# A change to a kernel

A Trainium2 kernel in raw Bass. Each change is traced through the code before it is run; then its result is given, and at the end why.

## The inputs

The reference program's inputs, by name, type and shape:

~~~text
x: float32 [64, 128, 256]
adj: float32 [64, 128, 128]
L0_gnn_Wq: float32 [256, 256]
L0_gnn_bq: float32 [256]
L0_gnn_Wk: float32 [256, 256]
L0_gnn_bk: float32 [256]
L0_gnn_Wv: float32 [256, 256]
L0_gnn_bv: float32 [256]
L0_gnn_Wo: float32 [256, 256]
L0_gnn_bo: float32 [256]
L0_gnn_g1: float32 [256]
L0_gnn_b1: float32 [256]
L0_gnn_g2: float32 [256]
L0_gnn_b2: float32 [256]
L0_gnn_Wf1: float32 [256, 1024]
L0_gnn_bf1: float32 [1024]
L0_gnn_Wf2: float32 [1024, 256]
L0_gnn_bf2: float32 [256]
L1_gnn_W1: float32 [256, 256]
L1_gnn_a_src1: float32 [8, 32]
L1_gnn_a_dst1: float32 [8, 32]
L1_gnn_g1: float32 [256]
L1_gnn_b1: float32 [256]
L1_gnn_W2: float32 [256, 256]
L1_gnn_a_src2: float32 [1, 256]
L1_gnn_a_dst2: float32 [1, 256]
L1_gnn_g2: float32 [256]
L1_gnn_b2: float32 [256]
~~~

## The kernel

This version passes the check below. Parts that the changes do not touch are left out, as marked.

~~~python
from contextlib import ExitStack
import concourse.bass as bass
from concourse import mybir
F32 = mybir.dt.float32
F32R = mybir.dt.float32r
ALU = mybir.AluOpType
ACT = mybir.ActivationFunctionType
AX = mybir.AxisListType.X
P = 128
D = 256
KT = D // P
G = 4
W4 = G * P
# ... lines 14 to 16 left out
FF = 4 * D
# ... lines 18 to 23 left out
RATIO_LIMIT = 5.5e34
FACTOR_LIMIT = 6.4e17
def wait_for(eng, sem, value):
    if isinstance(value, int) and value <= 0:
        return
    eng.wait_ge(sem, value)
def build(nc, x, adj, wq, bq, wk, bk, wv, bv, wo, bo, g1, b1, g2, b2, wf1, bf1, wf2, bf2,
          w1, as1, ad1, lg1, lb1, w2, as2, ad2, lg2, lb2, out):
# ... lines 32 to 37 stand in the diff
            return ctx.enter_context(nc.sbuf_tensor(name, shape, dt))
        def sem(name):
            return ctx.enter_context(nc.semaphore(name))
        def psum(name):
            return ctx.enter_context(nc.psum_tensor(name, [P, 512], F32))
        base_of_x = (nc.sbuf_base + 31) // 32 * 32
        x_all = sb("x_all", [P, NG * D])
        adj_in = [sb(f"adj_in{r}", [P, G, P]) for r in range(2)]
        ident = sb("ident", [P, P])
# ... lines 47 to 68 left out
        row_cap = sb("row_cap", [P, 1])
        half_row = sb("half_row", [P, 2])
        exp_bias = sb("exp_bias", [P, 1])
        st = sb("st", [P, G, 6])
        mv = sb("mv", [P, G, 2])
        ve = sb("ve", [P, G])
        rstd = sb("rstd", [P, G])
        neg_mr = sb("neg_mr", [P, G])
# ... lines 77 to 83 stand in the diff
            at = [base]
            def alloc(name, shape, dt=F32):
                t = nc.alloc_sbuf_tensor_at(name, shape, dt, offset=at[0])
                n = 4
                for d in shape[1:]:
                    n *= d
                at[0] += (n + 31) // 32 * 32
                assert at[0] <= limit, name
                return t
            return alloc
        o = overlay(base_of_x + 10 * G * D * 4, base_of_x + NG * D * 4)
        stage = {"wq": o("s_wq", [P, KT, D]), "wk": o("s_wk", [P, KT, D]), "wv": o("s_wv", [P, KT, D]),
                 "wo": wo_sb, "wf1": o("s_wf1", [P, KT, FF]), "wf2": o("s_wf2", [P, FT, D])}
        bv_col = o("bv_col", [P, KT])
        o = overlay(base_of_x + 6 * G * D * 4, base_of_x + 10 * G * D * 4)
        scaled = {"wf1": o("wf1_g", [P, KT, FF])}
        o = overlay(base_of_region, base_of_region + REGION)
        q_sb = [o(f"q{r}", [P, 2, W4]) for r in range(2)]
# ... lines 102 to 107 stand in the diff
        att_t = o("att_t", [P, D])
        nmx = o("nmx", [P, 2 * H])
        rsum = o("rsum", [P, H])
        rinv = o("rinv", [P, H])
        bv_wide = o("bv_wide", [P, KT, P])
        o = overlay(base_of_region, base_of_region + REGION)
        gh = o("gh", [P, FT, W4], F32R)
        gl = o("gl", [P, FT, W4], F32R)
        gf = [o(f"gf{r}", [P, W4]) for r in range(2)]
# ... lines 117 to 127 left out
        gt_all = overlay(at_wf1, at_wf1 + 4 * KT * FF * 4)("gt_all", [P, NG * P])
# ... lines 129 to 138 left out
        o = overlay(base_of_region, base_of_region + REGION)
        o_sb = [o(f"o_sb{r}", [P, G, H * HA]) for r in range(2)]
        pp = [o(f"pp{r}", [P, G, P]) for r in range(H)]
# ... lines 142 to 147 left out
        row_e = o("row_e", [P, W4])
        row_c = [o(f"row_c{r}", [P, W4]) for r in range(2)]
        inv = [o(f"inv{r}", [P, W4]) for r in range(2)]
        crec = o("crec", [P, G, H])
        xhd = [xh, o("xh2", [P, KT, W4], F32R)]
        xld = [xl, o("xl2", [P, KT, W4], F32R)]
        CA, CB, CC, CD = 0, NC, 2 * NC, 3 * NC
        F = [psum("F0"), psum("F1")]
# ... lines 156 to 158 left out
        ROWS_PS = F[1]
# ... lines 160 to 163 left out
        w_qkv, w_out, w_ff, w_l1, w_cols, w_late = (sem(n) for n in ("w_qkv", "w_out", "w_ff", "w_l1", "w_cols", "w_late"))
        s_ident = sem("s_ident")
        setup_dve = sem("setup_dve")
        setup_pe = sem("setup_pe")
        setup_act = sem("setup_act")
        setup_pool = sem("setup_pool")
        s_clear = sem("s_clear")
        x_in = [sem("x_in0"), sem("x_in1")]
        adj_ld = [sem("adj_ld0"), sem("adj_ld1")]
        ln_st, ln_mv, ln_ve, ln_rs, ln_xn, ln_t, ln_xh, ln_xl = (
            sem(n) for n in ("ln_st", "ln_mv", "ln_ve", "ln_rs", "ln_xn", "ln_t", "ln_xh", "ln_xl"))
# ... lines 175 to 180 stand in the diff
            sem(n) for n in ("a_l", "a_nm", "a_e", "a_tt", "a_pt", "a_o", "a_rs", "a_ri", "a_att", "a_at", "a_ac",
                             "a_wo", "a_x"))
        a_xb = sem("a_xb")
        b_xb = sem("b_xb")
        c_xb, d_xb = sem("c_xb"), sem("d_xb")
        b_h, b_gh, b_gl, b_o, b_x = (sem(n) for n in ("b_h", "b_gh", "b_gl", "b_o", "b_x"))
        c_gt, c_st_done, c_bq, c_h, c_hb, c_one = (
            sem(n) for n in ("c_gt", "c_st_done", "c_bq", "c_h", "c_hb", "c_one"))
        c_pp, c_o, c_ev, c_rec, c_att, c_x = (sem(n) for n in ("c_pp", "c_o", "c_ev", "c_rec", "c_att", "c_x"))
        r_mn, r_far, r_sh, r_e, r_c, r_t, r_q = (sem(n) for n in ("r_mn", "r_far", "r_sh", "r_e", "r_c", "r_t", "r_q"))
        r_inv = [sem("r_inv0"), sem("r_inv1")]
        d_clear = sem("d_clear")
        d_h, d_hc, d_sd, d_t, d_mx, d_tb, d_ex, d_cp = (
            sem(n) for n in ("d_h", "d_hc", "d_sd", "d_t", "d_mx", "d_tb", "d_ex", "d_cp"))
        d_q, d_ft, d_fc, d_pp, d_o, d_rec, d_y = (sem(n) for n in ("d_q", "d_ft", "d_fc", "d_pp", "d_o", "d_rec", "d_y"))
        y_out = [sem("y_out0"), sem("y_out1")]
        C_START, Y_START = 1, 16
        EPS = {CA: eps_l0, CB: eps_l0, CC: eps_l1, CD: eps_l1}
        def nm_count(c, first):
            return c if first == CA else c - (CC - NC)
        def xs(i, g):
            return x_all[:, bass.ds((i * G + g) * D, D)]
        def gts(i, g):
            return gt_all[:, bass.ds((i * G + g) * P, P)]
# ... lines 205 to 219 left out
        def _(dve):
# ... lines 221 to 225 left out
            def normalise(c, i, graphs=range(G)):
                dve.wait_ge(ln_rs, c + 1)
                wait_for(dve, ln_t, c * KT)
                for g in graphs:
                    dve.tensor_scalar(xn[:, g, :], xs(i, g), mv[:, g, 0:1], rstd[:, g:g + 1],
                                      ALU.subtract, ALU.mult).then_inc(ln_xn, 1)
            def ln_lo(c):
                for kt in range(KT):
                    dve.wait_ge(ln_xh, c * KT + kt + 1)
                    dve.tensor_tensor(xl[:, kt, :], F[kt][:], xh[:, kt, :].bitcast(F32), ALU.subtract).then_inc(ln_xl, 1)
# ... lines 236 to 241 left out
            def split(name, gain_at):
                hi, lo, w = whl[name][0], whl[name][1], stage[name]
                kts = w.shape[1]
                for kt in range(kts):
                    if gain_at is None:
                        done(dve.tensor_copy(hi[:, kt, :], w[:, kt, :]))
                    else:
                        done(dve.tensor_scalar(hi[:, kt, :], w[:, kt, :], cols[:, gain_at + kt:gain_at + kt + 1], None, ALU.mult))
                settle()
                for kt in range(kts):
                    if gain_at is None:
                        done(dve.tensor_tensor(lo[:, kt, :], w[:, kt, :], hi[:, kt, :].bitcast(F32), ALU.subtract))
                    else:
                        done(dve.scalar_tensor_tensor(out=lo[:, kt, :], in0=w[:, kt, :], scalar=cols[:, gain_at + kt:gain_at + kt + 1],
                                                      in1=hi[:, kt, :].bitcast(F32), op0=ALU.mult, op1=ALU.subtract))
# ... lines 257 to 267 left out
            ln_lo(CA)
# ... lines 269 to 272 left out
            done(dve.tensor_tensor(bcol[:, 0:4], BK[:, 4, 0:4], cols[:, 2:6], ALU.add))
            done(dve.tensor_tensor(bv_col[:], BK[:, 4, 4:6], cols[:, 6:8], ALU.add))
            settle()
            done(dve.tensor_scalar(bcol[:, 0:2], bcol[:, 0:2], LOGIT_SCALE, None, ALU.mult))
# ... lines 277 to 279 left out
            def setup_biases():
                dve.wait_ge(w_late, 16 * (len(later_cols) + 2))
                dve.wait_ge(setup_pe, 2)
                done(dve.tensor_tensor(bo_bc[:], BK[:, 5, 0:D], bo_bc[:], ALU.add))
                done(dve.tensor_tensor(bcol[:, 6:14], BK[:, 4, 6:14], cols[:, 14:22], ALU.add))
                setup_at["biases"] = steps[0]
            def setup_marks():
# ... lines 287 to 294 left out
                by_offset = [ident[:, n * 64:n * 64 + 64].rearrange("p (q o) -> p o q", q=2) for n in range(2)]
                by_quadrant = ident[:].rearrange("p (q o) -> p q o", q=2)
                done(dve.tensor_reduce(marks[:, 0:2], by_offset[0][:, 2:4, :], AX, ALU.add))
                done(dve.tensor_reduce(marks[:, 2:4], by_offset[1][:, 0:2, :], AX, ALU.add))
                done(dve.tensor_reduce(marks[:, 4:6], by_quadrant[:, :, 8:16], AX, ALU.add))
                settle()
                done(dve.tensor_tensor(half_row[:], marks[:, 0:2], marks[:, 2:4], ALU.add))
                done(dve.tensor_tensor(marks[:, 6:7], marks[:, 4:5], marks[:, 5:6], ALU.add))
                settle()
                done(dve.tensor_tensor(marks[:, 7:8], half_row[:, 0:1], half_row[:, 1:2], ALU.add))
                done(dve.tensor_scalar(row_sign[:], marks[:, 6:7], -2.0, 1.0, ALU.mult, ALU.add))
                done(dve.tensor_scalar(row_cap[:], marks[:, 6:7], FACTOR_LIMIT, 1.0, ALU.mult, ALU.add))
                settle()
                done(dve.tensor_scalar(own_row[:], marks[:, 7:8], -1.0, None, ALU.mult))
                done(dve.tensor_tensor(far_row[:], marks[:, 6:7], marks[:, 7:8], ALU.add))
                done(dve.scalar_tensor_tensor(out=row_cap[:], in0=marks[:, 7:8], scalar=RATIO_LIMIT, in1=row_cap[:], op0=ALU.mult, op1=ALU.add))
            def setup_sums(layer, side):
# ... lines 312 to 314 left out
                done(dve.tensor_tensor(prod[:], stage[name][:], a_bc[2 * layer + side][:].unsqueeze(1).to_broadcast([P, KT, D]), ALU.mult))
                settle()
                done(dve.tensor_reduce(wa[:, layer, side, :, 0:heads], prod[:].rearrange("p k (h d) -> p k h d", h=heads), AX, ALU.add))
            def setup_scores(layer):
                gain_at = (24, 28)[layer]
                settle()
                for side in range(2):
                    done(dve.tensor_tensor(wag[:, layer, side], wa[:, layer, side],
                                           cols[:, gain_at:gain_at + KT].unsqueeze(2).to_broadcast([P, KT, H]), ALU.mult))
                settle()
                if layer == 0:
                    for t in range(2):
                        for at, side, first_head in ((t, 0, 0), (66 + t, 0, 2), (64 + t, 1, 0), (2 + t, 1, 2)):
                            done(dve.tensor_scalar(wst[:, :, at:at + 33:32], wag[:, 0, side, :, 4 * t + first_head:4 * t + first_head + 2],
                                                   -0.8, None, ALU.mult))
                        for at, first_head in ((64 + t, 0), (2 + t, 2)):
                            heads = slice(4 * t + first_head, 4 * t + first_head + 2)
                            done(dve.tensor_tensor(wc[:, 0, :, at:at + 33:32], wa[:, 0, 0, :, heads], wa[:, 0, 1, :, heads], ALU.add))
                    for at in (8, 72):
                        done(dve.tensor_scalar(wst[:, :, at:at + H], wag[:, 0, 1], -1.0, None, ALU.mult))
# ... lines 335 to 339 left out
                else:
                    done(dve.tensor_tensor(wc[:, 1, :, 0:P:32], wa[:, 1, 0, :, 0:1].to_broadcast([P, KT, G]),
                                           wa[:, 1, 1, :, 0:1].to_broadcast([P, KT, G]), ALU.add))
# ... lines 343 to 348 left out
                                               hi[:, :, D + side:D + side + 1].bitcast(F32), ALU.subtract))
                    setup_at["scores"] = steps[0]
            def setup_constants():
                dve.wait_ge(setup_pe, 3)
                done(dve.tensor_scalar(cb[:], marks[:, 6:7], FACTOR_SHIFT, None, ALU.mult))
                settle()
                done(dve.scalar_tensor_tensor(out=cb[:], in0=F[1][:, 0:1], scalar=-0.8, in1=cb[:], op0=ALU.mult, op1=ALU.add))
                done(dve.tensor_scalar(turn_const[:, 0:1], F[1][:, 1:2], 0.8, None, ALU.mult))
# ... lines 357 to 366 stand in the diff
                dve.tensor_reduce(nmx[:, half * H:(half + 1) * H].rearrange("p (r q) -> p r q", r=2), LE[:, 2 * half:2 * half + 2],
                                  AX, ALU.max, negate=True).then_inc(a_nm, 1)
            def a_pt_out(sp, par, pp, r):
                dve.wait_ge(a_tt, sp * 4 + (r + 1))
                f = ft_sb[par][:, 2 * pp:2 * pp + 2, :].unsqueeze(2).to_broadcast([P, 2, KT, P])
                dve.tensor_tensor(pt_sb[pp][:, 4 * r:4 * r + 4, :].rearrange("p (g t) n -> p g t n", t=KT),
                                  LE[:, r].rearrange("p (g t) n -> p g t n", t=KT), f, ALU.mult).then_inc(a_pt, 1)
            def a_norm(s):
# ... lines 375 to 380 left out
                dve.tensor_tensor(att[:].rearrange("p (h d) -> p h d", d=HD), O_ps[:, :, 0:HD],
                                  rinv[:].unsqueeze(2).to_broadcast([P, H, HD]), ALU.mult).then_inc(a_att, 1)
            def a_resid(i, g, s):
                dve.wait_ge(a_wo, s + 1)
                dve.wait_ge(a_xb, i * G + g + 1)
                dve.tensor_tensor(xs(i, g), WO_ps, xs(i, g), ALU.add).then_inc(a_x, 1)
            def a_stats(i, half, par, graphs):
                final = isinstance(i, int) and i == NC - 1
                if graphs[0] == 0:
                    if final:
                        dve.wait_ge(a_x, G)
                    elif par == 0:
                        dve.wait_ge(x_in[1], (half + 1) * 16)
                    else:
                        dve.wait_ge(x_in[0], (half + 2) * 16)
                for n in graphs:
                    stats(i + CA + 1, 0 if final else i + 1, n)
            def a_step(i, half, par):
                first, tail = (isinstance(i, int) and i == n for n in (0, NC))
                for pp in range(2):
# ... lines 401 to 405 left out
                    if pp == 0 and not first:
                        ln_lo(i + CA)
                    if not first:
                        a_max(sp, 1)
                    if back:
                        a_norm(s - 2)
                    if old:
                        a_resid(*((i - 2, 1) if pp == 0 else (i - 2, 3)), s - 3)
                    if not first:
                        a_pt_out(sp, 1 - par, pp, 0)
                    if pp == 0 and not tail:
# ... lines 417 to 422 stand in the diff
                            setup_biases()
                    if back:
                        a_norm(s - 1)
                    if not first:
                        a_pt_out(sp, 1 - par, pp, 2)
                        a_pt_out(sp, 1 - par, pp, 3)
                    if pp == 0 and not tail:
                        a_stats(i, half, par, (2, 3))
                        dve.wait_ge(ln_st, (i + CA + 2) * G)
                    if back:
# ... lines 433 to 438 stand in the diff
            a_resid(NC - 1, 1, NG - 3)
            a_norm(NG - 1)
            a_resid(NC - 1, 2, NG - 2)
            a_resid(NC - 1, 3, NG - 1)
            def b_step(i, half, par):
                final = isinstance(i, int) and i == NC - 1
                nxt = 0 if final else i + 1
                for f in range(FT):
                    if f == 2:
                        dve.wait_ge(ln_st, (i + CB + 2) * G)
# ... lines 449 to 452 left out
                    if f < 2:
                        stats(i + CB + 1, nxt, 2 * f)
                        stats(i + CB + 1, nxt, 2 * f + 1)
                    if f == 2:
                        aggr(i + CB + 1)
                    if final and f == 2:
                        setup_constants()
                    if f == 4:
                        normalise(i + CB + 1, nxt)
                    if final and f == 5:
                        dve.wait_ge(b_x, 3 * G)
                        dve.wait_ge(ln_mv, (CC + 1) * G)
                        for g in range(G):
                            stats(CC + 1, 1, g)
                    if final and f == 6:
                        dve.wait_ge(ln_st, (CC + 2) * G)
                        dve.wait_ge(ln_xn, (CC + 1) * G)
                        aggr(CC + 1)
                    if final and f == 7:
                        dve.wait_ge(ln_mv, (CC + 2) * G)
                        for g in range(G):
                            stats(CC + 2, 2, g)
                ln_lo(i + CB + 1)
                for g in range(G):
# ... lines 477 to 482 left out
                    dve.tensor_tensor(xs(i, g), BK[:, 4 + g % 2, 0:D], xs(i, g), ALU.add).then_inc(b_x, 1)
# ... lines 484 to 492 left out
            def row_shifts(i):
                dve.wait_ge(r_far, i + 1)
                dve.wait_ge(r_mn, i + 1)
                dve.scalar_tensor_tensor(out=row_sh[:], in0=row_mn[:], scalar=own_row[:, 0:1], in1=far_mx[:],
                                         op0=ALU.mult, op1=ALU.add).then_inc(r_sh, 1)
# ... lines 498 to 501 left out
            def hb_out(e, par, n):
                dve.wait_ge(c_h, e * 2 + n + 1)
                wait_for(dve, c_o, (e - 1) * H)
                dve.tensor_tensor(hb_view(par)[:, 2 * n:2 * n + 2, :, 0:HD],
                                  F[n][:].rearrange("p (g h d) -> p g h d", g=2, h=H),
                                  bq_sb[par][:, 2 * n:2 * n + 2, :].unsqueeze(3).to_broadcast([P, 2, H, HD]),
                                  ALU.mult).then_inc(c_hb, 1)
            def far_stats(i):
                c = i + CC + 3
# ... lines 511 to 517 left out
            def lo_part(i, par):
                for kt in range(KT):
                    dve.wait_ge(ln_xh, (i + CC) * KT + kt + 1)
                    dve.tensor_tensor(xld[par][:, kt, :], BK[:, kt, :], xhd[par][:, kt, :].bitcast(F32), ALU.subtract).then_inc(ln_xl, 1)
            def c_scale(i, h):
                dve.wait_ge(r_q, i * 2 + h // 4 + 1)
                dve.wait_ge(c_gt, i + 1)
                wait_for(dve, c_o, (i - 1) * H + (h + 1))
                dve.scalar_tensor_tensor(out=pp[h][:].rearrange("p g n -> p (g n)"), in0=BK[:, h % 4, :], scalar=1.0,
                                         in1=gt_all[:, bass.ds(i * W4, W4)], op0=ALU.max, op1=ALU.mult).then_inc(c_pp, 1)
# ... lines 528 to 531 left out
            def d_bias(i):
# ... lines 533 to 535 left out
                dve.scalar_tensor_tensor(out=turn_bias[:], in0=turn_coef[:], scalar=d_max[:, 0:1], in1=turn_const[:],
                                         op0=ALU.mult, op1=ALU.add).then_inc(d_tb, 1)
# ... lines 538 to 540 left out
            def d_scale(i, g):
# ... lines 542 to 544 left out
                dve.scalar_tensor_tensor(out=pp[0][:, g, :], in0=BK[:, g, 0:P], scalar=f_col[:, g:g + 1], in1=gts(i, g),
                                         op0=ALU.max, op1=ALU.mult).then_inc(d_pp, 1)
            def d_norm(i, half, par, g):
                if g == 0:
                    dve.wait_ge(y_out[par], half * 16 + Y_START)
# ... lines 550 to 553 left out
                dve.scalar_tensor_tensor(out=y_sb[par][:, g, :], in0=BK[:, 4 + g % 2, 0:D], scalar=crec[:, g, 0:1],
                                         in1=xs(i, g), op0=ALU.mult, op1=ALU.add).then_inc(d_y, 1)
            def d_lo(i, par, kt):
                dve.wait_ge(ln_xh, (i + CD) * KT + kt + 1)
                dve.tensor_tensor(xld[par][:, kt, :], F[kt][:], xhd[par][:, kt, :].bitcast(F32), ALU.subtract).then_inc(ln_xl, 1)
            def c1_step(i, half, par):
# ... lines 560 to 570 left out
                dve.wait_ge(ln_st, (i + CC + 3) * G)
                dve.wait_ge(ln_nm, nm_count(i + CC + 1, CC))
                if back:
                    row_shifts(i)
                aggr(i + CC + 2)
# ... lines 576 to 602 left out
            def c2_step(i, half, par):
# ... lines 604 to 606 left out
                older = (i - 2, half - 1, par)
                prev = (i - 1, half - (1 - par), 1 - par)
# ... lines 609 to 641 left out
            for g in range(G):
                d_norm(NC - 1, NC // 2 - 1, 1, g)
        @block.sync
        def _(sp):
            def gate(sem, value):
                if isinstance(value, int) and value <= 0:
                    return
                sp.wait_ge(sem, value)
# ... lines 650 to 663 stand in the diff
                    sp.dma_start(stage["wo"][:], kp(wo)).then_inc(w_out, 16)
                if isinstance(i, int) and i == 1:
                    sp.wait_ge(w_cols, 16 * len(first_cols))
                    for w, name in ((wf1, "wf1"), (wf2, "wf2")):
                        sp.dma_start(stage[name][:], kp(w)).then_inc(w_ff, 16)
# ... lines 669 to 674 stand in the diff
                    sp.wait_ge(setup_pool, 3)
                    sp.wait_ge(setup_pe, 2)
            for r in range(2):
                sp.sem_inc(y_out[r], Y_START)
            load_a(0, 0, 0)
# ... lines 680 to 687 stand in the diff
            def c2_step(i, half, par):
                if not (isinstance(i, int) and i == 0):
                    gate(d_y, i * G)
                    sp.dma_start(out[bass.ds(i * G - G, G)].rearrange("g p d -> p g d"), y_sb[1 - par][:]).then_inc(y_out[1 - par], 16)
            gate(a_x, NG)
            for w, name in ((w1, "w1"), (w2, "w2")):
# ... lines 694 to 699 stand in the diff
            gate(d_y, NC * G)
            sp.dma_start(out[(NC - 1) * G:NC * G].rearrange("g p d -> p g d"), y_sb[1][:]).then_inc(y_out[1], 16)
            sp.wait_ge(y_out[0], Y_START + 16 * (NC // 2))
            sp.wait_ge(y_out[1], Y_START + 16 * (NC // 2))
        @block.gpsimd
        def _(pool):
            pool.sem_inc(c_att, C_START)
            pool.sem_inc(c_x, C_START)
            pool.memset(ident[:], 0.0).then_inc(s_ident, 1)
# ... lines 709 to 713 left out
            pool.affine_select(out=ident[:], in_=ident[:], compare_op=ALU.not_equal, fill=1.0, base=0,
# ... lines 715 to 717 left out
            def add_bias(i, first, bias, signal):
                for g in range(G):
                    pool.wait_ge(ln_xn, (i + first) * G + G)
                    pool.tensor_tensor(xs(i, g), xs(i, g), bias[:], ALU.add).then_inc(signal, 1)
            def setup_gain(name, gain_at):
                w = stage[name]
                pool.wait_ge(w_late, 16 * (len(later_cols) + 2))
                pool.tensor_tensor(scaled[name][:], w[:],
                                   cols[:, gain_at:gain_at + KT].unsqueeze(2).to_broadcast([P, KT, w.shape[2]]),
                                   ALU.mult).then_inc(setup_pool, 1)
# ... lines 728 to 733 left out
            def rstd_of(c, eps):
                pool.wait_ge(ln_mv, c * G + G)
                pool.tensor_tensor(ve[:], mv[:, :, 1], eps[:], ALU.add).then_inc(ln_ve, 1)
                pool.wait_ge(ln_ve, c + 1)
                pool.tensor_tensor(rstd[:], ve[:], neg_half[:], ALU.pow).then_inc(ln_rs, 1)
            def neg_mean_of(c, first):
                pool.wait_ge(ln_rs, c + 1)
                pool.tensor_tensor(ve[:], mv[:, :, 0], rstd[:], ALU.mult).then_inc(ln_mr, 1)
# ... lines 742 to 744 left out
            rstd_of(0, EPS[CA])
            for first, last in ((CA, NC - 1), (CB, NC - 1), (CC, NC - 1), (CD, NC - 1)):
                def norms(i, half, par, first=first):
                    final = isinstance(i, int) and i == NC - 1
                    if first == CC:
                        add_bias(i, CC, c1_bc, c_xb)
                        if not (isinstance(i, int) and i < 2):
                            residual_share(i - 2, par)
                    if first == CB:
                        add_bias(i, CB, bf2_bc, b_xb)
                    if first == CA and not (isinstance(i, int) and i == 0):
                        add_bias(i, CA, bo_bc, a_xb)
# ... lines 757 to 762 left out
                    elif first == CC:
                        pool.wait_ge(ln_xn, (i + CC + 2) * G)
                        rstd_of(i + CC + 2, EPS[CC])
                        neg_mean_of(i + CC + 2, CC)
                    else:
                        if first != CB:
                            pool.wait_ge(ln_xn, (i + first + 1) * G)
                        rstd_of(i + first + 1, EPS[first + NC] if final else EPS[first])
                        if first != CB:
                            neg_mean_of(i + first + 1, first)
                    if first == CA and isinstance(i, int) and i == 0:
# ... lines 774 to 776 left out
                        add_bias(0, CA, bo_bc, a_xb)
                    if first == CA and isinstance(i, int) and i == 1:
                        setup_lo("wf1", False, 1)
                        setup_lo("wf2", True, 2)
                    if first == CB and isinstance(i, int) and i == 0:
# ... lines 782 to 784 left out
                    if first == CB and isinstance(i, int) and i == 1:
                        setup_lo("w1", False, 3)
                        setup_lo("w2", False, 4)
                    if first == CC and not (isinstance(i, int) and i < 2):
                        residual_sum(i - 2)
                def residual_share(i, par):
                    for g in range(G):
                        pool.wait_ge(c_rec, i + 1)
                        wait_for(pool, c_x, i * G + C_START)
                        pool.tensor_tensor(atc[:, g, :].rearrange("p (h d) -> p h d", d=HD),
                                           o_sb[par][:, g, :].rearrange("p (h c) -> p h c", c=HA)[:, :, 0:HD],
                                           crec[:, g, :].unsqueeze(2).to_broadcast([P, H, HD]), ALU.mult).then_inc(c_att, 1)
                def residual_sum(i):
                    for g in range(G):
                        pool.wait_ge(c_xb, i * G + g + 1)
                        pool.wait_ge(c_att, i * G + g + 1 + C_START)
                        pool.tensor_tensor(xs(i, g), atc[:, g, :], xs(i, g), ALU.add).then_inc(c_x, 1)
                if first == CB:
# ... lines 803 to 806 left out
                if first == CC:
                    pool.wait_ge(setup_dve, setup_at["all"])
                    pool.wait_ge(ln_xn, (CC + 1) * G)
                    rstd_of(CC + 1, EPS[CC])
                    neg_mean_of(CC + 1, CC)
                chunks(pool, norms)
                if first == CC:
# ... lines 814 to 818 left out
        def _(act):
# ... lines 820 to 828 left out
            def setup_hi(name, from_stage, after_pool):
                act.wait_ge(setup_pool, after_pool)
                act.wait_ge(w_ff, 32)
                act.activation(whl[name][0][:, :, 0:stage[name].shape[2]], (stage if from_stage else scaled)[name][:],
                               ACT.Copy).then_inc(setup_act, 1)
            def ln_hi(c):
                for kt in range(KT):
                    act.wait_ge(ln_t, c * KT + kt + 1)
# ... lines 837 to 843 stand in the diff
                act.wait_ge(a_qk, i * 4 + n + 1)
                act.activation(dst, F[(n + 1) % 2][:], ACT.Identity, bias=bcol[:, n:n + 1],
                               scale=LOGIT_SCALE if n < 2 else 1.0).then_inc(a_qkev, 1)
            def a_v_out(i, par, n):
                act.wait_ge(a_v, i * 2 + n + 1)
                for e in range(2):
                    r = act.activation(v_sb[par][:, (2 * n + e) * H * HA:(2 * n + e + 1) * H * HA].rearrange("p (h c) -> p h c", c=HA)[:, :, 0:HD],
                                       F[1 - n][:, e * D:(e + 1) * D].rearrange("p (h c) -> p h c", c=HD), ACT.Copy)
                r.then_inc(a_vev, 1)
            def a_exps(sp, r):
                if r % 2 == 0:
                    act.wait_ge(a_nm, sp * 2 + (r // 2 + 1))
                for q in range(4):
                    j = 4 * r + q
                    e = act.activation(e_sb[:, j, :], LE[:, r, q, :], ACT.Exp, bias=nmx[:, j:j + 1], scale=1.0)
# ... lines 859 to 876 left out
            def a_step(i, half, par):
                first, tail = (isinstance(i, int) and i == n for n in (0, NC))
                for pp in range(2):
                    s, sp = i * G + (2 * pp - G), i * 2 + (pp - 2)
                    back = not (isinstance(s, int) and s < 2)
                    if pp == 0:
                        ln_hi(i + CA)
# ... lines 884 to 897 left out
                    if pp == 1 and not tail:
                        normalise(i, CA, (0, 1))
# ... lines 900 to 914 left out
                    if not tail:
                        if pp == 0:
                            a_qk_out(i, par, 2)
                        else:
                            normalise(i, CA, (2, 3))
                            a_v_out(i, par, 1)
            act.wait_ge(s_ident, 6)
            act.activation(warm[:], zero_g[:], ACT.Exp)
# ... lines 923 to 928 left out
            def b_step(i, half, par):
# ... lines 930 to 934 left out
                    act.activation(gf[f % 2][:], BK[:, f % 4, :], ACT.Gelu, bias=bcol[:, 6 + f:7 + f])
                    act.activation(gh[:, f, :], BK[:, f % 4, :], ACT.Gelu, bias=bcol[:, 6 + f:7 + f]).then_inc(b_gh, 1)
                ln_hi(i + CB + 1)
                if isinstance(i, int) and i == 0:
                    setup_hi("w1", False, 5)
                    setup_hi("w2", False, 5)
                if isinstance(i, int) and i == NC - 1:
                    act.wait_ge(setup_dve, setup_at["all"])
# ... lines 943 to 954 stand in the diff
                    normalise(i, CC, range(G))
                    far_minima(i)
                if back and not (isinstance(i, int) and i == 1):
# ... lines 958 to 964 stand in the diff
                inverse_rows(i, par, 0)
                if back:
                    c_out_copy(i - 1, 1 - par, 0)
                inverse_rows(i, par, 1)
            def hi_part(i, par):
                for kt in range(KT):
                    act.wait_ge(ln_t, (i + CC) * KT + kt + 1)
                    act.activation(xhd[par][:, kt, :], BK[:, kt, :], ACT.Copy).then_inc(ln_xh, 1)
# ... lines 973 to 979 left out
            def row_exps(i):
                act.wait_ge(r_sh, i + 1)
                wait_for(act, r_c, i)
                for g in range(G):
                    r = act.activation(row_e[:, g * P:(g + 1) * P], ROWS_PS[:, g * P:(g + 1) * P], ACT.Exp, bias=row_sh[:, g:g + 1],
# ... lines 985 to 992 left out
            def d_hi(i, par, kt):
                act.wait_ge(ln_t, (i + CD) * KT + kt + 1)
                act.activation(xhd[par][:, kt, :], F[kt][:], ACT.Copy).then_inc(ln_xh, 1)
# ... lines 996 to 1001 left out
            def d_exps(i):
                for n, (dst, at, scale) in enumerate(((b_row, 0, 0.8), (e_row, P, 1.0), (f_row, P, 0.2))):
                    act.wait_ge(d_tb, i + 1)
                    wait_for(act, d_ft, i)
                    act.activation(dst[:], T_ps[:, at:at + P], ACT.Exp,
# ... lines 1007 to 1015 left out
                act.activation(bq_sb[par][:], row, ACT.Copy).then_inc(c_bq, 1)
                act.activation(hb_view(par)[:, :, :, HD], row, ACT.Copy).then_inc(c_one, 1)
            def c_out_copy(i, par, k):
                first, heads = HEAD_GROUPS[k]
                if k == 0:
                    wait_for(act, c_att, (i - 1) * G + C_START)
                act.wait_ge(c_o, i * H + first + heads)
                act.activation(o_sb[par][:, :, first * HA:(first + heads) * HA],
                               BK[:, 4 + (par + k) % 2, 0:G * heads * HA].rearrange("p (g c) -> p g c", g=G), ACT.Copy).then_inc(c_ev, 1)
            act.activation(warm[:], zero_g[:], ACT.Gelu)
            act.wait_ge(a_x, NG)
            chunks(act, b_step)
            chunks(act, c1_step)
            last = (NC - 1) % 2
            c_out_copy(NC - 2, 1 - last, 1)
            c_out_copy(NC - 2, 1 - last, 2)
            normalise(0, CD, range(G))
            c_out_copy(NC - 1, last, 0)
            d_hi(1, 1, 0)
            d_hi(1, 1, 1)
            c_out_copy(NC - 1, last, 1)
            c_out_copy(NC - 1, last, 2)
            act.wait_ge(d_clear, 3)
            def c2_step(i, half, par):
# ... lines 1040 to 1060 left out
        def _(pe):
# ... lines 1062 to 1078 left out
            def ln_turn(c, banks=F):
                pe.wait_ge(ln_xn, c * G + G)
                for kt in range(KT):
                    for g in range(G):
                        r = pe.transpose(banks[kt][:, g * P:(g + 1) * P], xn[:, g, kt * P:(kt + 1) * P], ident[:])
# ... lines 1084 to 1109 left out
                r.then_inc(setup_pe, 1)
            def setup_constants():
                pe.wait_ge(setup_dve, setup_at["scores"])
                pe.wait_ge(ln_xl, (NC - 1 + CB) * KT + 2)
                for layer, b_at in ((0, 22), (1, 26)):
                    bias_column(F[1][:, layer:layer + 1], wc[:, layer], 0, b_at)
                for n, name in enumerate(("w1", "w2")):
                    r = broadcast_row(F[0][:, n * D:(n + 1) * D], lb_wide[n], name)
# ... lines 1118 to 1124 stand in the diff
                pe.wait_ge(a_qkev, i * 4 + 3 + n)
# ... lines 1126 to 1138 stand in the diff
                for g in range(2):
                    n = slice((2 * pp + g) * P, (2 * pp + g + 1) * P)
                    for t in range(KT):
                        for r in range(4):
                            rows = slice(r * HD, (r + 1) * HD)
                            m = pe.matmul(LE[:, r, 2 * g + t, :], q_sb[par][rows, t, n], k_sb[par][rows, t, n],
                                          start=True, stop=True, tile_position=(r * HD, 0))
                m.then_inc(a_l, 1)
            def a_turn(sp, r):
                pe.wait_ge(a_e, sp * 4 + (r + 1))
                for q in range(4):
                    m = pe.transpose(LE[:, r, q, :], e_sb[:, 4 * r + q, :], ident[:])
# ... lines 1151 to 1162 left out
            def a_attn_turn(s):
                pe.wait_ge(a_att, s + 1)
                for kt in range(KT):
                    m = pe.transpose(AT_ps[:, kt * P:(kt + 1) * P], att[:, kt * P:(kt + 1) * P], ident[:])
# ... lines 1167 to 1173 left out
            def a_step(i, half, par):
                first, tail = (isinstance(i, int) and i == n for n in (0, NC))
                for pp in range(2):
# ... lines 1177 to 1179 left out
                    before = (i - 2, par, 1) if pp == 0 else (i - 1, 1 - par, 0)
# ... lines 1181 to 1184 left out
                    if pp == 0:
                        wait_for(pe, a_vev, i * 2)
                        ln_turn(i + CA)
                        if first:
                            setup_projections()
                        if isinstance(i, int) and i == 1:
                            setup_biases()
                    if back:
                        a_av(s - 2, sp - 1, *before, 0)
                    if old:
# ... lines 1195 to 1201 stand in the diff
                            a_proj(i, 3)
                    if not first:
                        a_turn(sp, 0)
                    if pp == 0 and not tail:
                        a_proj(i, 0)
                    if back:
                        a_attn_turn(s - 2)
                    if pp == 1 and not tail:
# ... lines 1210 to 1212 left out
                    if back:
                        a_av(s - 1, sp - 1, *before, 1)
# ... lines 1215 to 1241 left out
            def b_step(i, half, par):
                pe.wait_ge(ln_xl, (i + CB) * KT + 2)
# ... lines 1244 to 1248 left out
                ln_turn(i + CB + 1)
                hi, lo = whl["wf2"]
                for g in range(G):
# ... lines 1252 to 1255 left out
                        pe.wait_ge(b_gl, i * FT + f + 1)
                        pe.matmul(dst, gh[:, f, n], hi[:, f, :], start=(f == 0), stop=False)
                        pe.matmul(dst, gl[:, f, n], hi[:, f, :], start=False, stop=False)
                        r = pe.matmul(dst, gh[:, f, n], lo[:, f, :], start=False, stop=(f == FT - 1))
                    r.then_inc(b_o, 1)
                    if isinstance(i, int) and i == NC - 2 and g == 2:
                        setup_constants()
                    if isinstance(i, int) and i == NC - 1:
# ... lines 1264 to 1270 stand in the diff
                wait_for(pe, c_pp, (i - 2) * H + 6)
                ln_turn(i + CC, [BK[:, kt, :] for kt in range(KT)])
            def d_ln_turn(i, kt):
                pe.wait_ge(ln_xn, (i + CD) * G + G)
                pe.wait_ge(ln_xl, (i + CD) * KT)
                for g in range(G):
                    r = pe.transpose(F[kt][:, g * P:(g + 1) * P], xn[:, g, kt * P:(kt + 1) * P], ident[:])
                r.then_inc(ln_t, 1)
            def c_st(i, kt, par):
                pe.wait_ge(ln_xl, (i + CC) * KT + 2)
# ... lines 1281 to 1284 left out
            def row_turn(i, par):
                pe.wait_ge(r_c, i + 1)
                for g in range(G):
                    r = pe.transpose(ROWS_PS[:, g * P:(g + 1) * P], row_c[par][:, g * P:(g + 1) * P], ident[:])
# ... lines 1289 to 1315 left out
            def c_h_out(g, par):
                r = tall(F[g // 2][:, (g % 2) * D:(g % 2 + 1) * D], "w1", g, g % 2 == 0, par)
                if g % 2 == 1:
                    r.then_inc(c_h, 1)
            def c1_step(i, half, par):
                back = not (isinstance(i, int) and i == 0)
                far = back and not (isinstance(i, int) and i == 1)
                if back:
                    pe.wait_ge(ln_xl, (i + CC) * KT + 2)
                    ratios(i - 1, 1 - par, 0)
                    pe.wait_ge(c_hb, i * 2)
                    c_st(i, 0, par)
                    c_st(i, 1, par)
                if far:
# ... lines 1330 to 1338 stand in the diff
                    c1_turn(i + 1)
                else:
                    pe.wait_ge(b_x, NG)
                row_turn(i, par)
                if back:
                    for h in range(4):
                        c_av(i - 1, 1 - par, h)
                pe.wait_ge(c_one, i + 1)
# ... lines 1347 to 1356 left out
            pe.wait_ge(ln_xl, (CD + 1) * KT)
# ... lines 1358 to 1368 left out
            def d_h_of(i, par, g):
# ... lines 1370 to 1376 left out
                for kt in range(KT):
                    pe.wait_ge(ln_xl, (i + CD) * KT + kt + 1)
                    r = pe.matmul(dst, xld[par][:, kt, n], hi[:, kt, :], start=False, stop=(kt == KT - 1))
                r.then_inc(d_h, 1)
            def d_turn(i):
                pe.wait_ge(d_sd, i + 1)
                pe.wait_ge(d_hc, i * G + 1)
                for k in range(2):
                    r = pe.transpose(T_ps[:, k * P:(k + 1) * P], sd[:, k, :], ident[:])
                r.then_inc(d_t, 1)
            def d_outer(i):
# ... lines 1388 to 1394 left out
                pe.matmul(FC_ps, f_row[:], ident[:, 0:P:32], start=True, stop=True).then_inc(d_ft, 1)
# ... lines 1396 to 1399 left out
            def c2_step(i, half, par):
# ... lines 1401 to 1422 left out
_INS = ['x', 'adj', 'L0_gnn_Wq', 'L0_gnn_bq', 'L0_gnn_Wk', 'L0_gnn_bk', 'L0_gnn_Wv', 'L0_gnn_bv', 'L0_gnn_Wo', 'L0_gnn_bo',
# ... lines 1424 to 1426 left out
def kernel(**inputs):
# ... lines 1428 to 1433 left out
    for name in _INS:
        a = _np.ascontiguousarray(inputs[name])
        arrays[f"in_{name}_dram"] = a
        args.append(nc.dram_tensor(f"in_{name}_dram", a.shape, _mybir.dt.from_np(a.dtype), kind="ExternalInput").ap())
    args.append(nc.dram_tensor("out_0_dram", inputs["x"].shape, _mybir.dt.float32, kind="ExternalOutput").ap())
# ... lines 1439 to 1441 left out
~~~

## The check

Each version is built for the chip and then run in the instruction-level simulator with its race detector on. The run must end, and the outputs must be finite and agree with the reference within bounds. A version can fail by a data race, a semaphore race, a deadlock, NaN or inf, wrong values, a read of memory that it has not written, or a refusal by the build. The simulator fills memory that was never written with NaN and refuses most reads of bytes that still belong to an earlier tile.

## Change 1, to the kernel above

~~~diff
--- before.py
+++ after.py
@@ -32,6 +32,7 @@
     NG = x.shape[0]
     NC = NG // G
     assert x.shape[1:] == (P, D) and NC >= 4 and NC % 2 == 0
+    adj_kept = nc.dram_tensor("adj_kept", [NC, P, G * P], F32, kind="Internal").ap()
     ctx = ExitStack()
     with ctx:
         def sb(name, shape, dt=F32):
@@ -77,7 +78,7 @@
         xn = sb("xn", [P, G, D])
         xh = sb("xh", [P, KT, W4], F32R)
         xl = sb("xl", [P, KT, W4], F32R)
-        REGION = 58 * 1024
+        REGION = 60 * 1024
         base_of_region = (nc.sbuf_base + 31) // 32 * 32
         sb("region", [P, REGION // 4 + 8])
         def overlay(base, limit):
@@ -102,6 +103,7 @@
         k_sb = [o(f"k{r}", [P, 2, W4]) for r in range(2)]
         v_sb = [o(f"v{r}", [P, G * H * HA]) for r in range(2)]
         ft_sb = [o(f"ft{r}", [P, G, P]) for r in range(2)]
+        adj_tr = [o(f"adj_tr{r}", [P, G * P]) for r in range(2)]
         e_sb = o("e_sb", [P, 2 * H, P])
         pt_sb = [o(f"pt_sb{r}", [P, 2 * H, P]) for r in range(2)]
         att = o("att", [P, D])
@@ -175,6 +177,7 @@
         ln_mr = sem("ln_mr")
         ln_nm = sem("ln_nm")
         adj_t = sem("adj_t")
+        adj_st = [sem("adj_st0"), sem("adj_st1")]
         sp_gates = sem("sp_gates")
         a_et, a_ft, a_qk, a_qkev, a_v, a_vev = (sem(n) for n in ("a_et", "a_ft", "a_qk", "a_qkev", "a_v", "a_vev"))
         a_l, a_nm, a_e, a_tt, a_pt, a_o, a_rs, a_ri, a_att, a_at, a_ac, a_wo, a_x = (
@@ -357,10 +360,14 @@
                 done(dve.tensor_copy(c1_bc[:], F[0][:, 0:D]))
                 done(dve.tensor_copy(c2_bc[:], F[0][:, D:2 * D]))
                 setup_at["all"] = steps[0]
+            def adj_turn(half, par):
+                dve.wait_ge(adj_ld[par], (half + 1) * 64)
+                wait_for(dve, adj_st[par], half * 16)
+                dve.transpose(adj_tr[par][:], adj_in[par][:].rearrange("p g n -> p (g n)")).then_inc(adj_t, 1)
             def a_ft_out(i, par):
                 dve.wait_ge(a_et, i + 1)
                 f = ft_sb[par][:].rearrange("p g n -> p (g n)")
-                dve.scalar_tensor_tensor(out=f, in0=F[0][:], scalar=1.0 / 3.0, in1=f, op0=ALU.add, op1=ALU.mult).then_inc(a_ft, 1)
+                dve.scalar_tensor_tensor(out=f, in0=adj_tr[par][:], scalar=1.0 / 3.0, in1=f, op0=ALU.add, op1=ALU.mult).then_inc(a_ft, 1)
             def a_max(sp, half):
                 if half == 0:
                     dve.wait_ge(a_l, sp + 1)
@@ -417,6 +424,8 @@
                         a_ft_out(i, par)
                     if not first:
                         a_pt_out(sp, 1 - par, pp, 1)
+                    if pp == 1 and not (isinstance(i, int) and i >= NC - 1):
+                        adj_turn(half + par, 1 - par)
                     if pp == 0 and not tail:
                         a_stats(i, half, par, (0, 1))
                         if isinstance(i, int) and i == 1:
@@ -433,6 +442,7 @@
                         a_resid(*((i - 2, 2) if pp == 0 else (i - 1, 0)), s - 2)
                     if pp == 0 and not tail:
                         aggr(i + CA + 1)
+            adj_turn(0, 0)
             chunks(dve, a_step)
             a_step(NC, NC // 2, 0)
             a_norm(NG - 2)
@@ -650,14 +660,20 @@
                 sp.sem_inc(sp_gates, 1)
             def kp(w):
                 return w.rearrange("(k p) n -> p k n", p=P)
-            def load_adj(i, half, par):
-                sp.dma_start(adj_in[par][:], adj[bass.ds(i * G, G)].rearrange("g p n -> p g n")).then_inc(adj_ld[par], 16)
+            def load_adj(i, par):
+                blocks = adj[bass.ds(i * G, G)].rearrange("g (r p) (c n) -> c p g r n", p=32, n=32)
+                for c in range(4):
+                    sp.dma_start(adj_in[par][c * 32:(c + 1) * 32].rearrange("p g (r n) -> p g r n", n=32),
+                                 blocks[c]).then_inc(adj_ld[par], 16)
+            def keep_adj(i, par):
+                gate(adj_t, i + 1)
+                sp.dma_start(adj_kept[bass.ds(i, 1)].rearrange("o p n -> p (o n)"), adj_tr[par][:]).then_inc(adj_st[par], 16)
             def load_a(i, half, par):
                 gate(x_in[par], half * 16)
                 sp.dma_start(x_all[:, bass.ds(i * G * D, G * D)].rearrange("p (g d) -> p g d", d=D),
                              x[bass.ds(i * G, G)].rearrange("g p d -> p g d")).then_inc(x_in[par], 16)
                 gate(adj_t, i - 1)
-                load_adj(i, half, par)
+                load_adj(i, par)
                 if isinstance(i, int) and i == 0:
                     for w, name in ((wq, "wq"), (wk, "wk"), (wv, "wv")):
                         sp.dma_start(stage[name][:], kp(w)).then_inc(w_qkv, 16)
@@ -669,6 +685,7 @@
             def a_step(i, half, par):
                 if not (isinstance(i, int) and i == NC - 1):
                     load_a(i + 1, half + par, 1 - par)
+                keep_adj(i, par)
                 if par == 1 and not (isinstance(i, int) and i == 1):
                     sp.wait_ge(setup_dve, setup_at["biases"])
                     sp.wait_ge(setup_act, 2)
@@ -680,8 +697,9 @@
             sp.wait_ge(s_clear, 2)
             chunks(sp, a_step)
             def load_c(i, par, first):
-                gate(adj_t, i + (first - CB - 1))
-                sp.dma_start(adj_in[par][:], adj[bass.ds(i * G, G)].rearrange("g p n -> p g n")).then_inc(adj_ld[par], 16)
+                gate(c_gt, i - 1)
+                sp.dma_start(adj_in[par][:].rearrange("p g n -> p (g n)"),
+                             adj_kept[bass.ds(i, 1)].rearrange("o p n -> p (o n)")).then_inc(adj_ld[par], 16)
             def c1_step(i, half, par):
                 if not (isinstance(i, int) and i == NC - 1):
                     load_c(i + 1, 1 - par, CC)
@@ -694,6 +712,8 @@
                 sp.dma_start(stage[name][:], kp(w)).then_inc(w_l1, 16)
             for n, a in enumerate((as1, ad1, as2, ad2)):
                 sp.dma_start(a_bc[n][:], a.rearrange("h k -> (h k)").partition_broadcast(P)).then_inc(w_l1, 16)
+            for r in range(2):
+                gate(adj_st[r], NC // 2 * 16)
             load_c(0, 0, CC)
             chunks(sp, c1_step)
             chunks(sp, c2_step)
@@ -837,7 +857,7 @@
                     act.activation(xh[:, kt, :], F[kt][:], ACT.Copy).then_inc(ln_xh, 1)
             def a_adj(i, par):
                 act.wait_ge(adj_t, i + 1)
-                act.activation(ft_sb[par][:].rearrange("p g n -> p (g n)"), F[0][:], ACT.Exp,
+                act.activation(ft_sb[par][:].rearrange("p g n -> p (g n)"), adj_tr[par][:], ACT.Exp,
                                bias=exp_bias[:, 0:1], scale=2.0).then_inc(a_et, 1)
             def a_qk_out(i, par, n):
                 dst = (q_sb, k_sb)[n // 2][par][:, n % 2, :]
@@ -943,12 +963,12 @@
                 if isinstance(i, int) and i == NC - 1:
                     act.activation(warm[:], zero_g[:], ACT.Exp)
                     normalise(0, CC, range(G))
-                    gt_out(0)
+                    gt_out(0, 0, 0)
                     far_minima(0)
                     row_exps(0)
-            def gt_out(i):
-                act.wait_ge(adj_t, i + NC + 1)
-                act.activation(gt_all[:, bass.ds(i * W4, W4)], F[0][:], ACT.Exp).then_inc(c_gt, 1)
+            def gt_out(i, half, par):
+                act.wait_ge(adj_ld[par], NC // 2 * 64 + (half + 1) * 16)
+                act.activation(gt_all[:, bass.ds(i * W4, W4)], adj_in[par][:].rearrange("p g n -> p (g n)"), ACT.Exp).then_inc(c_gt, 1)
             def c1_step(i, half, par):
                 back = not (isinstance(i, int) and i == 0)
                 if back:
@@ -958,7 +978,7 @@
                     c_out_copy(i - 2, par, 1)
                     c_out_copy(i - 2, par, 2)
                 if back:
-                    gt_out(i)
+                    gt_out(i, half, par)
                     row_exps(i)
                 hi_part(i + 1, 1 - par)
                 bq_out(i, par)
@@ -1118,7 +1138,7 @@
                 r.then_inc(setup_pe, 1)
             pe.wait_ge(s_ident, 6)
             def a_proj(i, n):
-                wait_for(pe, *(((ln_xl, (i + CA) * KT + 2)), (a_ft, i + 1), (a_qkev, i * 4 + 1), (a_qkev, i * 4 + 2))[n])
+                wait_for(pe, *(((ln_xl, (i + CA) * KT + 2)), (ln_xl, (i + CA) * KT + 2), (a_qkev, i * 4 + 1), (a_qkev, i * 4 + 2))[n])
                 wide(F[(n + 1) % 2][:], ("wq", "wk")[n // 2], (n % 2) * P).then_inc(a_qk, 1)
             def a_vproj(i, g):
                 n, e = g // 2, g % 2
@@ -1126,13 +1146,6 @@
                 r = tall(F[1 - n][:, e * D:(e + 1) * D], "wv", g, e == 0)
                 if e == 1:
                     r.then_inc(a_v, 1)
-            def adj_turn(c, half, par, first):
-                before = {CA: 0, CC: NC // 2}[first]
-                pe.wait_ge(adj_ld[par], (half + 1 + before) * 16)
-                pe.wait_ge(ln_xl, c * KT + 1)
-                for g in range(G):
-                    r = pe.transpose(F[0][:, g * P:(g + 1) * P], adj_in[par][:, g, :], ident[:])
-                r.then_inc(adj_t, 1)
             def a_logits(sp, i, par, pp):
                 pe.wait_ge(a_qkev, i * 4 + 4)
                 wait_for(pe, a_pt, sp * 4)
@@ -1195,7 +1208,6 @@
                         a_out(s - 3)
                     if not tail:
                         if pp == 0:
-                            adj_turn(i + CA, half, par, CA)
                             if first:
                                 pe.wait_ge(setup_dve, setup_at["splits"])
                         else:
@@ -1264,7 +1276,6 @@
                         if g == 0:
                             c_st(0, 0, 0)
                             c_st(0, 1, 0)
-                            adj_turn(CC, 0, 0, CC)
                         if g == 1:
                             c1_turn(1)
             def c1_turn(i):
@@ -1330,9 +1341,7 @@
                     for h in range(4, H):
                         c_av(i - 2, par, h)
                 if back:
-                    adj_turn(i + CC, half, par, CC)
                     ratios(i - 1, 1 - par, 1)
-                pe.wait_ge(c_gt, i + 1)
                 c_h_out(0, par)
                 c_h_out(1, par)
                 if back:
~~~

### Trace

1. Hunks, in order.
- DRAM tensor `adj_kept` [NC, P, 512] is added.
- `REGION` goes from 58 to 60 KiB, and `adj_tr[0..1]`, 2048 B each, is placed after `ft_sb`.
- Semaphores `adj_st[0..1]` are added.
- DVE gains `adj_turn`; `a_ft_out` reads `adj_tr` instead of `F[0]`. The calls are one before the loop, then one per step at `pp == 1` for chunk i+1.
- sync: `load_adj` becomes four DMAs (64 per load). `keep_adj` stores `adj_tr`. `load_c` reads `adj_kept` behind `c_gt`. Two `adj_st` gates precede `load_c(0, 0, CC)`.
- ACT: `a_adj` reads `adj_tr`; `gt_out` reads `adj_in` behind `adj_ld`.
- PE: `adj_turn` and its three calls go, `a_proj(i, 1)` waits on `ln_xl`, and the `c_gt` wait before `c_h_out` goes.

2. Is the blockwise transpose the right one? `"g (r p) (c n) -> c p g r n"` puts adj[g, 32r+p, 32c+n] at partition 32c+p, column (g, 32r+n). The Trainium skill's VectorE page says that a DVE transpose turns each 32×32 block independently. The result at partition 32c+n, column (g, 32r+p) is adj[g, 32r+p, 32c+n], the full transpose of each graph. Values agree.

3. `adj_ld` counts. Four DMAs × 16 = 64 per load; chunk i has half = i // 2. Chunk 0 waits for 64 on `adj_ld[0]`, chunk 2 for 128. Load i+1 is gated on `adj_t` ≥ i, so chunk i-1's transpose, which waited for its whole load, precedes any new increment of that semaphore. In phase C the base is `NC // 2 * 64`, then 16 each. `load_c(2)` gates on `c_gt` ≥ 1, so load 0 is complete. No two loads share a count in flight.

4. `adj_tr` inside phase A. `adj_turn(half + par, 1 - par)` in step i writes `adj_tr[1-par]`, last used by chunk i-1. Its readers are ACT `a_adj(i-1)`, seen by DVE through `dve.wait_ge(a_et, i + 1)` in step i-1, DVE's own earlier `a_ft_out`, and the store, covered by `wait_for(dve, adj_st[par], half * 16)`. For chunk 2 that is 16, the store of chunk 0; for chunk 15 it is 112, the seven odd stores up to chunk 13. Within the phase reuse is ordered.

5. Does ACT's early `a_adj(i)` overwrite `ft_sb[par]` while DVE still reads chunk i-2? `adj_t` ≥ i+1 now arrives before `a_pt_out(sp, 1 - par, pp, 2)` and `..., 3` of step i-1, so `adj_t` no longer orders it. In ACT's step, `ln_hi(i + CA)` stands first; it waits on `ln_t` from PE's `ln_turn`. The call of `a_logits` is left out, but logits for the pair must precede `a_turn(sp, 0)`, and no visible line between `ln_turn` and it holds that call, so it lies earlier. There `wait_for(pe, a_pt, sp * 4)` covers all four readers of the previous pair.

6. `a_ft` now has no printed waiter. Is `ft_sb` still finished before `a_pt_out` of the next step? DVE later issues `stats`, and `dve.wait_ge(ln_st, (i + CA + 2) * G)` waits for those; DVE is a strict FIFO, with several instructions and that wait between. The read follows the write.

7. PE `F[0]`. `a_proj(i, 1)` writes `F[0]`; `ln_xl` ≥ (i+CA)·2+2 means that `ln_lo` read both banks, and each of its reads waited for `ln_xh`. In C, `c_h_out(0, par)` writes `F[0]` without `c_gt`: for i > 0 `pe.wait_ge(c_hb, i * 2)` covers `hb_out`'s reads. For i = 0, `c_st(0, 0, 0)` has waited for `ln_xl` ≥ CC·2+2, which DVE issues after `setup_constants` read `F[0]`. ACT no longer reads that bank for the adjacency.

8. `gt_out(0, 0, 0)` writes the first 2 KiB of `gt_all`, over wf1 weights. ACT has by then read every GELU input of the final step, and those come from the wf1 matmuls, so they are complete. `adj_kept` is read after both `gate(adj_st[r], NC // 2 * 16)`.

9. Liveness. Sync `keep_adj(0)` needs `adj_t` = 1 from DVE's pre-loop `adj_turn(0, 0)`; the weight DMAs printed under `i == 0` and `i == 1` are issued before it. `keep_adj(i)` follows `load_a(i+1)`, and `adj_turn` for i+1 needs only that load and an older store. In C, load i+1 needs `c_gt` = i, and `gt_out(i-1)` needs load i-1. No cycle appears.

10. Region sum, taking HA = 33 (32 values and a sum column; the line is left out): q 8192, k 8192, v 8448, ft 4096 gives 28928. `adj_tr0` is 28928–30976, `adj_tr1` 30976–33024. Then e 8192, pt 16384, att and att_t 2048, small tiles 128, bv_wide 1024: 60800 ≤ 61440. It fits. The SBUF total cannot be formed.

11. Who else owns those bytes? Phase B overlays the same base: `gh` 0–16384, `gl` 16384–32768, `gf0` 32768–34816. So `adj_tr0` lies under `gl` f = 6 and 7, and `adj_tr1` lies under `gl` f = 7 and, for its last 256 B, under `gf0`. One more column in HA shifts these by 256 B and leaves the overlap.

12. Is the last store's read of `adj_tr` ordered before phase B writes there? With NC = 16, the stores of chunks 14 and 15 raise `adj_st[0]` and `adj_st[1]` to 128. DVE's highest waits are 112, for chunks 12 and 13. The name is new, so the diff holds every wait on it: the only 128 is sync's `gate(adj_st[r], NC // 2 * 16)`, after `gate(a_x, NG)` and after the `w_l1` DMAs.

13. Does anything carry sync's knowledge to the writers? ACT enters B with `act.wait_ge(a_x, NG)`. `a_x` comes from DVE, whose chain reaches `adj_t` (the transpose), not the store's completion. After the gate sync issues `load_c(0, 0, CC)`, whose `adj_ld` ACT meets only in the last `b_step`. The `w_l1` DMAs are issued before the gate, and no printed line waits for them. So `act.activation(gf[f % 2][:], ...)` in `b_step(0)` and the DVE writes of `gl` stand against two DMA reads with nothing between. The stores probably finish long before in time, but no edge says so. Waits on `sp_gates` are not printed.

14. Remaining: `"o p n -> p (o n)"` merges a size-1 dimension; whether the builder accepts it is not shown. `scalar_tensor_tensor` has two SBUF inputs, both at partition 0, which is legal.

15. Weighing. Values, counts, liveness and the phase-A reuse close. One fault remains: the final `adj_kept` stores read `adj_tr` while phase B reuses the bytes without waiting on `adj_st`. The missing edge holds on every schedule, so the race detector should report it at the first `gf`/`gl` writes. The forecast is a data race.

Verdict before the run: it fails with a data race (chance of passing: 14 in 100).

### Result

The version failed with a data race.

~~~text
RaceCondition: Single-core race (core 0)
WRITE(gf0_77) without proper synchronization with prior op READ(adj_tr1_65) that updates adj_st1 to 128, but this WRITE only waited on adj_st1 >= 112. The prior op is SDMA packets on HWDGE queue of SP (qSPDynamicHW) engines 0,1,2,3,4,5,6,7,8,9,10,11,12,13,14,15 (#101 on engine 0).
Prior Instruction I-3042 :  SP DMACopy out=[dt.float32@adj_kept_set+983040:[[512, 128], [1, 512]]] in=[dt.float32@adj_tr1_65_set:[[512, 128], [1, 512]]] queue=qSPDynamicHW mode=Copy oob_is_err=True cce_op=AluOpType.bypass single_packet=False ant_dge_precooked=True  update:S[adj_st1]+=16
Current Instruction I-4824 : ACT Activation wait:S[b_h]>=1 out=[dt.float32@gf0_77_set:[[512, 128], [1, 512]]] in=[dt.float32@BK_set:[[3072, 128], [1, 512]], dt.float32@bcol_set+6:[[14, 128], [1, 1]], 1, 0] func=ActivationFunctionType.Gelu 
~~~

## Trying a fix

Steps 11 to 13 found this fault: the `adj_tr1` store that raises `adj_st1` to 128 still reads under `gf0`, whose first GELU knows only 112. ACT must wait for both final counts before phase B; DVE's `gl` writes likely inherit that through `b_gh`.

~~~diff
--- before.py
+++ after.py
@@ -1045,4 +1045,6 @@
             act.activation(warm[:], zero_g[:], ACT.Gelu)
             act.wait_ge(a_x, NG)
+            for r in range(2):
+                act.wait_ge(adj_st[r], NC // 2 * 16)
             chunks(act, b_step)
             chunks(act, c1_step)
~~~

Each parity has NC // 2 stores of 16, so the new waits mean that every store has finished reading before the first `gf` write. The stores do not need ACT's phase B, so no cycle arises. No later increment of `adj_st` exists. The `gl` order rests on a left-out wait, and phases B and C have not yet run with the new loads, so a hidden second fault remains possible; passing is more likely. Chance of passing: 82 in 100.

The patched version passed the check.

The run confirms that the waits on ACT order the last stores before the phase-B writes of `gf0` and, by the left-out `gl` lines likely behind `b_gh`, of `gl`; it was not run on a chip. The patch cures the fault and keeps the whole change. ACT's part of phase B now starts only after both last stores have completed. The message names only `adj_tr1` and `gf0`; that `adj_tr0` lies under `gl` rests on the layout of step 11.

## Why change 1 failed

The deciding rule is the one of the Trainium skill's DMA page: a DMA is finished only when its full semaphore increment has arrived, and here the writer is not ordered after that count. DVE's reuse waits stop one store short of it.

Before the change the transposed adjacency went to PSUM `F[0]`, and in the printed lines no phase-A DMA read the overlaid region, so `a_x` sufficed at the entry to phase B.

On a chip the overwrite is equally unordered and could corrupt the stored adjacency, so harm is possible. The store is issued well before `a_x` ends, so it is likely rare; not run.

The trace in hindsight. Step 12 decided it by its counts, with no wait for the final count on any phase-B writer, and step 13 named the very pair. The message confirms the counts for `adj_st1` and the pair of `adj_tr1` and `gf0`, and with them NC = 16, which step 12 took as given. It does not report the writes of `gl` that step 13 also named.

The HA = 33 of step 10 is an assumption; the reported pair confirms that `adj_tr1` and `gf0` overlap. Step 5 inferred the place of the left-out `a_logits` call, and step 13 took DVE as the writer of `gl` from left-out lines. The patched version keeps the rearrange "o p n -> p (o n)" that step 14 doubted, so the build accepts it.

To carry over. When a new DMA store reads a buffer inside an overlaid region, check that every write of the next phase to those bytes is ordered after the last store's read, as here by a wait for the last store's full semaphore count. Waits made only before a buffer's reuse in the loop do not cover its last store, and a wait on another engine helps only if the writer is ordered after that wait.
